# A change to a kernel

A Trainium2 kernel in raw Bass. Each change is traced through the code before it is run; then its result is given, and at the end why.

## The inputs

From the reference program:

~~~python
kernel_name = 'mk_metaformer_d2_conv_nhwc768_r2_d189d4'
~~~

The reference program's inputs, by name, type and shape:

~~~text
x: float32 [1, 32, 32, 384]
L0_conv_qkv_w: float32 [384, 1152]
L0_conv_qkv_b: float32 [1152]
L0_conv_proj_w: float32 [384, 384]
L0_conv_proj_b: float32 [384]
L0_conv_rel_pos_h: float32 [63, 32]
L0_conv_rel_pos_w: float32 [63, 32]
L0_ffn_Wr: float32 [384, 8]
L0_ffn_br: float32 [8]
L0_ffn_Wgu: float32 [8, 384, 768]
L0_ffn_bgu: float32 [8, 768]
L0_ffn_Wd: float32 [8, 384, 384]
L0_ffn_bd: float32 [8, 384]
L1_conv_w_qkv: float32 [640, 384]
L1_conv_w_out: float32 [384, 384]
L1_ffn_Wg_s: float32 [1, 384, 768]
L1_ffn_Wu_s: float32 [1, 384, 768]
L1_ffn_Wd_s: float32 [1, 768, 384]
L1_ffn_Wg_r: float32 [8, 384, 768]
L1_ffn_Wu_r: float32 [8, 384, 768]
L1_ffn_Wd_r: float32 [8, 768, 384]
L1_ffn_W_router: float32 [384, 8]
L1_ffn_expert_bias: float32 [8]
~~~

## The kernel

This version passes the check below. Parts that the changes do not touch are left out, as marked.

~~~python
from contextlib import ExitStack
import concourse.bass as bass
from concourse import mybir
F32 = mybir.dt.float32
F32R = mybir.dt.float32r
I32 = mybir.dt.int32
U32 = mybir.dt.uint32
ACT = mybir.ActivationFunctionType
ALU = mybir.AluOpType
AX = mybir.AxisListType
P = 128
GRID = 32
T = GRID * GRID
NT = T // P
C = 384
KC = C // P
D = 32
G = P // D
QK_SCALE = D ** -0.5
REL_SCALE = D ** 0.5
BANK = 512
HALF = T // BANK
WIN = 7
MASKED = -float(2 ** 100)
E = 8
TOP = 2
# ... lines 27 to 31 left out
        self.eng, self.sem, self.n, self.off = eng, sem, 0, None
# ... lines 33 to 47 left out
        self.layer, self.I, self.slots = layer, inner, slots
        self.IC = inner // P
        self.blocks = ROUTED_BLOCKS
        self.blocks_before = layer * ROUTED_BLOCKS
def build(nc, x, qkv_w, qk_b, v_b, proj_w, proj_b, rel_both, Wr0, br0, Wgu0, bgu0, Wd0, bd0,
          w_qkv1, w_out1, Wg_s, Wu_s, Wd_s, Wg_r, Wu_r, Wd_r, Wr1, br1, out):
    ctx = ExitStack()
    base = [nc.sbuf_base + (-nc.sbuf_base) % 64]
# ... lines 56 to 65 left out
    with ctx:
        def sem(name):
            return ctx.enter_context(nc.semaphore(name))
        X = sb("X", [P, NT, C])
        lane = base[0]
# ... lines 71 to 73 left out
        base[0] = lane + 4 * 4 * 2 * BANK
        XnT = sb("XnT", [P, KC, T])
        ident = sb("ident", [P, P])
        before = sb("before", [P, P])
# ... lines 78 to 115 left out
        end_i = [sb(f"end_i{n}", [P, 16], I32) for n in range(2)]
# ... lines 117 to 130 left out
        arena = base[0]
        STACK = 4 * G * T
        def at(name, shape, offset, dt=F32):
            size = 4
            for n in shape[1:]:
                size *= n
            assert arena + offset + size <= nc.sbuf_usable_end, (name, arena + offset + size, nc.sbuf_usable_end)
            return nc.alloc_sbuf_tensor_at(name, shape, dt, offset=arena + offset)
# ... lines 139 to 153 left out
        Wgu, Wd = [at("Wgu0", [P, 4, KC, 768], 0)], [at("Wd0", [P, 4, 3, C], 36864)]
# ... lines 155 to 161 left out
        KS.append([ks1, ks1])
        QA.append([at("QA10", [P, G, T], 108544, F32R), at("QA11", [P, G, T], STACK, F32R)])
        QB.append([at("QB10", [P, G, T], 0, F32R), at("QB11", [P, G, T], 2 * STACK, F32R)])
        q_part1 = at("q_part1", [P, KC, 2, T], 3 * STACK, F32R)
        expS3 = at("expS3", [P, 2, 2 * BANK], 3 * STACK)
        sum_exp3 = at("sum_exp3", [P, BANK], 132608)
        weighted_exp3 = at("weighted_exp3", [P, BANK], 132608 + 4 * BANK)
        exp_acc1 = at("exp_acc1", [P, 2, G, BANK], 73728)
        k_part1 = at("k_part1", [P, 2, T], 73728, F32R)
# ... lines 171 to 178 stand in the diff
        hid.append(at("hid1", [P, 2, I1], 55296 + 4 * 2 * I1))
        hidT.append(at("hidT1", [P, 2, I1 // P, P], 55296 + 4 * 4 * I1))
        shared_hidT = at("shared_hidT", [P, I1 // P, T], 82944)
        shared_gate = at("shared_gate", [P, 2, BANK], 107520)
        xn_hi = at("xn_hi", [P, KC, T], 111616, F32R)
        slot_gu, slot_d = 4 * KC * 2 * I1, 4 * (I1 // P) * C
        gu_hi = at("gu_hi", [P, KC, 2 * I1], slot_gu, F32R)
        gu_lo = at("gu_lo", [P, KC, 2 * I1], 2 * (slot_gu + slot_d), F32R)
# ... lines 187 to 197 stand in the diff
        assert base[0] <= arena, (base[0], arena)
        PS = ctx.enter_context(nc.psum_tensor("PS", [P, 8, BANK], F32))
        xn_rows = nc.dram_tensor("xn_rows", [T, C], F32, kind="Internal").ap()
        xs = nc.dram_tensor("block_rows_in", [ROUTED_BLOCKS * P, C], F32, kind="Internal").ap()
# ... lines 202 to 259 left out
        normalised = sem("normalised")
# ... lines 261 to 264 left out
        table_psum = sem("table_psum")
        index_ready = sem("index_ready")
        xn_stored = sem("xn_stored")
        xs_zeroed = sem("xs_zeroed")
# ... lines 269 to 276 stand in the diff
        gap_ready = sem("gap_ready")
        exp_gap = sem("exp_gap")
        picked_ready = sem("picked_ready")
        rank_psum = sem("rank_psum")
        tables_ready = sem("tables_ready")
        shared_in = sem("shared_in")
        xn_hi_ready = sem("xn_hi_ready")
        xn_lo_ready = sem("xn_lo_ready")
        gu_hi_ready = sem("gu_hi_ready")
        gu_lo_ready = sem("gu_lo_ready")
        shared_psum = sem("shared_psum")
        shared_silu = sem("shared_silu")
        shared_hid = sem("shared_hid")
        shared_y = sem("shared_y")
        shared_added = sem("shared_added")
        w_in = sem("w_in")
        xb_in = [[sem(f"xb_in{la}{n}") for n in range(4)] for la in range(2)]
        bT_psum = sem("bT_psum")
        bT_act = sem("bT_act")
# ... lines 296 to 303 left out
        y_stored = [[sem(f"y_stored{la}{n}") for n in range(2)] for la in range(2)]
        got_in = [sem(f"got_in{n}") for n in range(4)]
        added = sem("added")
        out_done = sem("out_done")
# ... lines 308 to 314 stand in the diff
            return 16 * sum(dmas[la][ch] for la in range(2) for ch in range(KC)
                            if (la, ch) <= (layer, c) and ch % 2 == c % 2)
        JOBS = [2 * KC * HALF + 16, (KC + 1) * HALF]
        def jobs(layer):
# ... lines 319 to 326 left out
            assert len(every) == JOBS[layer]
# ... lines 328 to 334 left out
        def job_number(layer, kind, a):
            last = max(n for n, j in enumerate(jobs(layer)) if j[0] == kind and j[1] <= a)
# ... lines 337 to 341 left out
        def units(layer):
            out = []
            for half in range(HALF):
                for kt in range(NT):
                    lo, hi = (0, NT - 1) if layer == 0 else (kt - 1, kt + 1)
                    lo, hi = max(lo, 4 * half), min(hi, 4 * half + 3)
                    if lo <= hi:
                        out.append((half, kt, (lo - 4 * half) * P, (hi + 1 - 4 * half) * P))
# ... lines 350 to 356 left out
        PV_BEFORE = [0, KC * U[0]]
        TILES = G * NT // HALF
        BLOCKS = KC * HALF
# ... lines 360 to 363 left out
        TAIL_CUTS = 4
# ... lines 365 to 402 left out
        def normalised_before(hb):
            return (BLOCKS - 1 + TAIL_CUTS) * (hb // BLOCKS) + hb % BLOCKS
# ... lines 405 to 433 left out
        def _(sp):
# ... lines 435 to 453 left out
            def place(dst, src, done):
                sp.dma_start(dst.bitcast(F32), src).then_inc(done, 16)
# ... lines 456 to 459 left out
            def place_direct(dst, src, kind, done):
                for g in range(G):
                    rows = src[D * g:D * g + D] if kind == "qk" else src[g:P:G]
# ... lines 463 to 487 left out
            def expert(e, slot):
                one = lambda w: w[bass.ds(e, 1)].rearrange("a k n -> (a k) n")
                sp.dma_start(Wgu[0][:, slot], one(Wgu0).rearrange("(k p) n -> p k n", p=P)).then_inc(w_in, 16)
                sp.dma_start(Wd[0][:, slot], one(Wd0).rearrange("(k p) n -> p k n", p=P)).then_inc(w_in, 16)
                sp.dma_start(bgu[:, slot, :], bgu0[bass.ds(e, 1)].rearrange("a n -> (a n)").partition_broadcast(P)).then_inc(w_in, 16)
                sp.dma_start(bd[:, slot, :], bd0[bass.ds(e, 1)].rearrange("a n -> (a n)").partition_broadcast(P)).then_inc(w_in, 16)
            def arrived(q):
                sp.wait_ge(w_in, q * W_LOAD[0])
# ... lines 496 to 499 left out
            def later_experts():
                m = moes[0]
                sp.wait_ge(tables_ready, 1)
                for q in range(m.slots, E):
                    done = sp.value_load(end_i[0][0:1, q:q + 1], min_val=1, max_val=m.blocks)
                    arrived(q)
                    sp.wait_ge(y_dve, done + m.blocks_before)
                    expert(q, q % m.slots)
            def routed_rows():
                m = moes[1]
                def load(b, place):
                    sp.dma_start(xb[:, place, :], xs[bass.ds(b * P, P), :]).then_inc(xb_in[1][place], 16)
                def step(b, place, more):
# ... lines 513 to 516 left out
                    sp.dma_start(ys[bass.ds(b * P, P), :], yb[:, place % 2, :]).then_inc(y_stored[1][place % 2], 16)
                sp.wait_ge(scattered, 16 * TOP * NT)
# ... lines 519 to 563 left out
            sp.wait_ge(sums_psum, BLOCKS)
# ... lines 565 to 583 left out
            for half in range(HALF):
                cols = slice(half * BANK, (half + 1) * BANK)
# ... lines 586 to 608 left out
            sp.wait_ge(sums_psum, 2 * BLOCKS)
# ... lines 610 to 620 left out
        def _(pool):
# ... lines 622 to 624 left out
            st.wait(pool.affine_select(out=ident[:, :], in_=ident[:, :], compare_op=ALU.not_equal, fill=1.0,
                                       base=0, pattern=[[-1, P]], channel_multiplier=1))
            pool.sem_inc(ident_ready, 1)
# ... lines 628 to 630 left out
            for g in range(G):
                rows = slice(D * g, D * g + D)
                st.wait(pool.tensor_scalar(relh_bd[rows, :, g], rel_t[rows, 0, :], REL_SCALE, None, ALU.mult))
                st.wait(pool.tensor_scalar(relw_bd[rows, :, g], rel_t[rows, 1, :], REL_SCALE, None, ALU.mult))
            window = bass.AP(relh_bd, 0, [[relh_bd[:, :, :].ap[0][0], P], [G, GRID], [G, GRID], [1, G]])
            first = relh_bd[:, 0:GRID, :].rearrange("p i (a g) -> p i a g", a=1).broadcast_to([P, GRID, GRID, G])
            st.wait(pool.tensor_tensor(rel_diff[:, :, :, :], window, first, ALU.subtract))
            pool.sem_inc(rel_ready, 1)
            st.wait(pool.memset(ones[:, :], 1.0))
            st.wait(pool.affine_select(out=before[:, :], in_=ones[:, :], compare_op=ALU.is_gt, fill=0.0,
                                       base=0, pattern=[[1, P]], channel_multiplier=-1))
            st.wait(pool.iota(iota_e[:, :], pattern=[[1, E]], base=0, channel_multiplier=0,
                              allow_small_or_imprecise_dtypes=True))
            st.wait(pool.iota(iota_blk[:, :], pattern=[[1, 32]], base=0, channel_multiplier=0,
                              allow_small_or_imprecise_dtypes=True))
            st.wait(pool.iota(thresholds[:, :], pattern=[[P, 8]], base=0, channel_multiplier=0,
                              allow_small_or_imprecise_dtypes=True))
            st.wait(pool.iota(token[:, :], pattern=[[P, NT]], base=0, channel_multiplier=1,
                              allow_small_or_imprecise_dtypes=True))
            st.wait(pool.memset(thresholds[:, 0:1], -1.0))
            pool.sem_inc(pool_const, 1)
            kc = key_const[:, :].rearrange("p (h w) -> p h w", w=GRID)
            st.wait(pool.memset(key_const[:, :], 0.0))
            st.wait(pool.affine_select(out=kc[D:2 * D], in_=kc[D:2 * D], compare_op=ALU.not_equal, fill=1.0,
                                       base=-(GRID - 1), pattern=[[1, GRID], [0, GRID]], channel_multiplier=1))
            st.wait(pool.affine_select(out=kc[2 * D:3 * D], in_=kc[2 * D:3 * D], compare_op=ALU.not_equal, fill=1.0,
                                       base=-(GRID - 1), pattern=[[0, GRID], [1, GRID]], channel_multiplier=1))
            pool.sem_inc(pool_const, 1)
            st.wait(pool.memset(mask_const[:, :], 0.0))
            mc = mask_const[:, :].rearrange("p (h w) -> p h w", w=GRID)
            for lo, hi, start, slope in ((0, 3, 0, 0), (3, 28, 0, 1), (28, 32, 25, 0)):
                n = hi - lo
                for rows, by_row in ((slice(D, 2 * D), True), (slice(2 * D, 3 * D), False)):
                    view = mc[rows, lo:hi, :] if by_row else mc[rows, :, lo:hi]
                    pat = (lambda s: [[s, n], [0, GRID]]) if by_row else (lambda s: [[0, GRID], [s, n]])
                    st.wait(pool.affine_select(out=view, in_=view, compare_op=ALU.is_ge, fill=MASKED,
                                               base=GRID - 1 - start, pattern=pat(-slope), channel_multiplier=-1))
                    st.wait(pool.affine_select(out=view, in_=view, compare_op=ALU.is_ge, fill=MASKED,
                                               base=start + WIN - 1 - (GRID - 1), pattern=pat(slope),
                                               channel_multiplier=1))
            pool.sem_inc(pool_const, 1)
            for layer in range(2):
# ... lines 673 to 682 left out
                if layer:
                    for half in range(HALF):
                        cols = slice(half * BANK, (half + 1) * BANK)
                        pool.wait_ge(job_dve, JOBS[0] + JOBS[1] // HALF * half + 1)
                        for dst, src in ((KS[1][0][0:D], k_part(1, 0, False)), (KS[1][0][3 * D:P], k_part(1, 0, True))):
                            for g in range(G):
                                pool.dma_start(dst[:, g, cols].bitcast(F32),
                                               src[D * g:D * g + D, cols].bitcast(F32)).then_inc(k_in[1] if half else k_early, 16)
# ... lines 691 to 710 left out
                def normalise(hb, cuts):
# ... lines 712 to 714 left out
                    for i in range(cuts):
                        pool.wait_ge(inverted, normalised_before(hb) + i + 1)
                        at_half = hb % HALF * BANK + i * n
                        pool.tensor_tensor(attT[:, hb // HALF % KC, at_half:at_half + n], weighted[:, i * n:(i + 1) * n],
                                           sums[:, i * n:(i + 1) * n], ALU.mult).then_inc(normalised, 1)
                def accumulate_windows(hb, v):
# ... lines 721 to 724 left out
                    if hb < BLOCKS + 2 and v == 0:
# ... lines 726 to 736 left out
                def gather_blocks():
                    pool.wait_ge(normalised, normalised_before(BLOCKS - 1) + TAIL_CUTS)
                    pool.iota(iota_low[:, :], pattern=[[1, P]], base=0, channel_multiplier=0,
                              allow_small_or_imprecise_dtypes=True).then_inc(low_ready, 1)
                    def load(b):
                        pool.indirect_dma_start(
                            xb[:, b % 4, :], None, xn_rows[:, :],
                            bass.IndirectOffsetOnAxis(ap=index[:, b:b + 1], axis=0)).then_inc(xb_in[0][b % 4], 16)
# ... lines 745 to 747 left out
                        load(b)
                    for b in range(m.blocks):
                        if b + 4 < m.blocks:
                            pool.wait_ge(bT_psum, m.blocks_before + b + 1)
# ... lines 752 to 771 stand in the diff
                        for t in range(NT):
                            pool.indirect_dma_start(
# ... lines 774 to 793 stand in the diff
                            accumulate_windows(hb, v)
                    if layer == 0:
                        for v in range(PER_HALF):
                            accumulate(hb, v)
                    if hb > BLOCKS * layer:
                        normalise(hb - 1, 1)
                normalise(BLOCKS * (layer + 1) - 1, TAIL_CUTS)
                pool.wait_ge(sums_psum, BLOCKS * (layer + 1))
# ... lines 802 to 807 left out
                for par in range(2):
                    pool.wait_ge(y_stored[layer][par], 16 * ((m.blocks + 1 - par) // 2))
                for t in range(NT):
                    if t >= 4 or layer:
                        pool.wait_ge(added, NT * layer + max(t - 3, 0))
                    for k in range(TOP):
                        pool.indirect_dma_start(
                            got[:, t % 4, k, :], None, ys[:, :],
                            bass.IndirectOffsetOnAxis(ap=row_i[:, k, t:t + 1], axis=0)).then_inc(got_in[t % 4], 16)
        @block.scalar
        def _(act):
            def ln_and_transposes(n):
                def root(half):
                    act.wait_ge(var_ready, 2 * n + half + 1)
                    tiles = slice(NT // 2 * half, NT // 2 * (half + 1))
                    act.activation(std[:, tiles], var_eps[:, tiles], ACT.Sqrt).then_inc(std_ready, 1)
                def copy(half, kc):
                    act.wait_ge(xT_psum, 6 * n + 3 * half + kc + 1)
                    act.activation(XnT[:, kc, half * BANK:(half + 1) * BANK], PS[:, 3 * half + kc, :],
                                   ACT.Copy).then_inc(xT_act, 1)
                root(0)
                for kc in range(KC):
                    copy(0, kc)
                root(1)
                copy(1, 0)
            for layer in range(2):
                if layer:
                    act.wait_ge(y_dve, ROUTED_BLOCKS)
                    for low in QB[1]:
                        act.activation(low[2 * D:P, :, :].rearrange("p g t -> p (g t)"),
                                       ones[2 * D:P, 0:1].broadcast_to([2 * D, G * T]), ACT.Copy, scale=0.0)
# ... lines 839 to 841 left out
                for n, (kind, a, b) in enumerate(jobs(layer)):
                    act.wait_ge(job_psum, JOBS[0] * layer + n + 1)
                    bank = job_bank(layer, n)
                    cols = slice(b * BANK, (b + 1) * BANK)
                    if kind == "q":
# ... lines 847 to 850 left out
                        else:
                            act.activation(q_part(1, a, False)[:, cols], PS[:, bank, :], ACT.Copy).then_inc(hi_act, 1)
                        continue
                    if kind == "k":
# ... lines 855 to 859 left out
                        else:
                            act.activation(k_part(1, a, False)[:, cols], PS[:, bank, :], ACT.Copy).then_inc(hi_act, 1)
                        continue
                    dst, src = rel_views(kind, False, a, bank)
                    act.activation(dst, src, ACT.Copy).then_inc(hi_act, 1)
                base = PV_BEFORE[layer]
                def copy_rows(c, half, pair):
# ... lines 867 to 873 left out
                    rows = 1 if layer == 0 else D
# ... lines 875 to 878 left out
                def unit_exp(c, unit, lo, hi, pair):
                    act.wait_ge(score_psum, unit * 2 + (2 * base + c * (2 * U[layer]) + pair + 1))
                    number = c * U[layer] + unit
                    if pair == 0 and layer:
                        if number >= 3:
                            hb, v = divmod(number - 3, PER_HALF1)
                            act.wait_ge(pv_done, base + number - 2)
                            act.wait_ge(summed_pool, added_through(BLOCKS + hb, v))
# ... lines 887 to 899 left out
                def copy_values(t):
                    act.wait_ge(v_psum, NT * layer + t + 1)
                    act.activation(V[:, t, 0:v_width], PS[:, 6 + t % 2, 0:v_width], ACT.Copy).then_inc(v_copied, 1)
                for t in range(VALUES_AHEAD[layer]):
                    copy_values(t)
                def buffers_free(hb):
                    if hb >= 2:
                        act.wait_ge(normalised, normalised_before(hb - 1))
                def copy_weighted(hb):
                    c, half = hb // HALF % KC, hb % HALF
                    act.wait_ge(pv_done, base + U[layer] * c + U[layer] // 2 * (half + 1))
                    buffers_free(hb)
                    act.activation(norm_buffers(hb)[1][:, :], PS[:, 6, :], ACT.Copy).then_inc(weighted_copied, 1)
                def copy_sums(hb):
                    act.wait_ge(sums_psum, hb + 1)
                    buffers_free(hb)
                    act.activation(norm_buffers(hb)[0][:, :], PS[:, 7, :], ACT.Copy).then_inc(sums_copied, 1)
# ... lines 917 to 924 left out
                for c in range(KC):
                    for unit, (half, kt, lo, hi) in enumerate(units(layer)):
# ... lines 927 to 932 left out
                        hb = BLOCKS * layer + HALF * c + half
# ... lines 934 to 937 left out
                copy_sums(BLOCKS * (layer + 1) - 1)
                copy_weighted(BLOCKS * (layer + 1) - 1)
                m = moes[layer]
                ln_and_transposes(2 * layer + 1)
                def round_weights(chunks):
                    act.wait_ge(shared_in, 16 * 3)
                    for f in chunks:
                        act.activation(chunk_of(gu_hi, f), chunk_of(shared_gu, f), ACT.Copy).then_inc(gu_hi_ready, 1)
                if layer:
                    round_weights(range(1))
                for half in range(HALF):
                    cols = slice(half * BANK, (half + 1) * BANK)
                    if layer:
                        if half:
                            act.wait_ge(xT_dve, 2 * (2 * layer + 2))
                        for kc in range(KC):
                            act.wait_ge(xT_act, 4 * (2 * layer + 1) + 3 + half)
                            act.activation(xn_hi[:, kc, cols], XnT[:, kc, cols], ACT.Copy).then_inc(xn_hi_ready, 1)
                    act.wait_ge(logits_psum, 2 * layer + half + 1)
                    act.activation(logits_t[0:E, cols], PS[0:E, 6 + half, :], ACT.Identity,
# ... lines 958 to 962 left out
                if layer:
                    round_weights(range(3, m.IC))
                o = m.blocks_before
                if layer:
                    for n in range(HALF * m.IC):
                        act.wait_ge(shared_psum, n + 1)
                        if n >= 2:
                            act.wait_ge(shared_hid, n - 1)
                        act.activation(shared_gate[:, n % 2, :], PS[:, 2 * (n % 3), :], ACT.Silu).then_inc(shared_silu, 1)
                act.activation(warm[:, :], ones[:, 0:1], ACT.Silu if layer else ACT.Sigmoid)
                def copy_xT(b, par):
# ... lines 974 to 980 stand in the diff
                    else:
                        act.wait_ge(pre_dve, b + 1)
                    if not (isinstance(b, int) and b < 2):
                        act.wait_ge(hid_done, b + (o - 1))
                    if layer:
                        act.activation(gated[layer][:, par, 0:m.I], flat(3 * par, 3)[:, 0:m.I], ACT.Silu).then_inc(gate_act, 1)
                    else:
                        act.activation(gated[layer][:, par, 0:m.I], pre[:, par, 0:m.I], ACT.Sigmoid, scale=ALPHA).then_inc(gate_act, 1)
                def copy_hT(b, par):
# ... lines 990 to 992 left out
                    act.activation(hidT[layer][:, par, 0:3].rearrange("p k n -> p (k n)"),
                                   PS[:, 3 * par, 0:3 * P], ACT.Copy).then_inc(hT_copied, 1)
                def step(b, place, more):
                    par = place % 2
                    copy_hT(b, par)
                    if more >= 2:
                        copy_xT(b + 2, par)
                    if more >= 1:
# ... lines 1001 to 1006 left out
        def _(dve):
            st = Steps(dve, dve_step)
            def normalise(n, half, eps):
                tiles = range(NT // 2 * half, NT // 2 * (half + 1))
                ts = slice(tiles[0], tiles[-1] + 1)
# ... lines 1012 to 1017 left out
                for t in tiles:
                    dve.tensor_scalar(Xn[:, t, :], X[:, t, :], mv[:, t, 0:1], rstd[:, t:t + 1],
                                      ALU.subtract, ALU.mult).then_inc(xn_ready, 1)
            def copy_transposes(n):
                for kc in (1, 2):
                    dve.wait_ge(xT_psum, 6 * n + 3 + kc + 1)
                    dve.tensor_copy(XnT[:, kc, BANK:2 * BANK], PS[:, 3 + kc, :]).then_inc(xT_dve, 1)
# ... lines 1025 to 1029 left out
            for layer in range(2):
# ... lines 1031 to 1038 left out
                for n, (kind, a, b) in enumerate(jobs(layer)):
                    bank = job_bank(layer, n)
                    cols = slice(b * BANK, (b + 1) * BANK)
                    dve.wait_ge(hi_act, JOBS[0] * layer + n + 1)
                    if kind in ("q", "k"):
                        column = a if kind == "q" else KC + a
                        bias = qk_bias[:, column:column + 1] if layer == 0 else 0.0
                        part = q_part if kind == "q" else k_part
                        dve.scalar_tensor_tensor(part(layer, a, True)[:, cols], PS[:, bank, :], bias,
                                                 part(layer, a, False)[:, cols].bitcast(F32), ALU.add,
                                                 ALU.subtract).then_inc(job_dve, 1)
                    else:
                        dst, src = rel_views(kind, True, a, bank)
                        hi, _ = rel_views(kind, False, a, bank)
                        dve.tensor_tensor(dst, src, hi.bitcast(F32), ALU.subtract).then_inc(job_dve, 1)
# ... lines 1054 to 1129 left out
                if layer:
                    for half in range(HALF):
                        cols = slice(half * BANK, (half + 1) * BANK)
                        for kc in range(KC):
                            dve.wait_ge(xn_hi_ready, KC * half + kc + 1)
                            dve.tensor_tensor(xn_lo[kc][:, cols], XnT[:, kc, cols], xn_hi[:, kc, cols].bitcast(F32),
                                              ALU.subtract).then_inc(xn_lo_ready, 1)
# ... lines 1137 to 1145 left out
                dve.tensor_tensor(gap[:, :], top8[:, :, 1], top8[:, :, 0], ALU.subtract).then_inc(gap_ready, 1)
# ... lines 1147 to 1157 left out
                def hidden_tile(n):
                    half, f = n // m.IC, n % m.IC
                    dve.wait_ge(shared_silu, n + 1)
                    dve.tensor_tensor(shared_hidT[:, f, half * BANK:(half + 1) * BANK], shared_gate[:, n % 2, :],
                                      PS[:, 2 * (n % 3) + 1, :], ALU.mult).then_inc(shared_hid, 1)
# ... lines 1163 to 1181 left out
                st.wait(dve.tensor_tensor(start_row[:, :], blk_cum[3][:, :], blk_cum[0][:, :], ALU.subtract))
                st.wait(dve.tensor_scalar(start_row[:, :], start_row[:, :], float(P), None, ALU.mult))
                st.wait(dve.tensor_tensor(place[:, :, :], tile_cum[3][:, :, :], tile_cum[0][:, :, :], ALU.subtract))
# ... lines 1185 to 1194 left out
                else:
                    pairs = TOP * NT
                    st.wait(dve.tensor_scalar(row_high[:, :, :], row_f[:, :, :], 1.0 / P, (P - 1.0) / (2 * P), ALU.mult, ALU.subtract))
                    st.wait(dve.tensor_scalar(row_high[:, :, :], row_high[:, :, :], float(3 * 2 ** 22), None, ALU.add))
                    st.wait(dve.tensor_scalar(row_high[:, :, :], row_high[:, :, :], float(3 * 2 ** 22), None, ALU.subtract))
# ... lines 1200 to 1223 left out
                dve.sem_inc(tables_ready, 1)
# ... lines 1225 to 1228 left out
                if layer:
                    for n in range(3, HALF * m.IC):
# ... lines 1231 to 1237 left out
                def hidden(b, par):
                    I = m.I
                    if layer:
# ... lines 1241 to 1243 left out
                        dve.tensor_tensor(hid[layer][:, par, 0:I], gated[layer][:, par, 0:I], flat(3 * par, 3)[:, I:2 * I],
                                          ALU.mult).then_inc(hid_done, 1)
                        return
                    q = dve.value_load(ord_i[layer][0:1, bass.ds(b, 1)], min_val=0, max_val=E - 1)
                    dve.wait_ge(gu_psum, b + 1)
                    s = q % m.slots
                    dve.wait_ge(w_in, (q + 1) * W_LOAD[layer])
                    st.wait(dve.tensor_tensor(pre[:, par, 0:2 * I], flat(3 * par, 2)[:, 0:2 * I],
                                              bgu[:, bass.ds(s, 1), :].rearrange("p a n -> p (a n)"), ALU.add))
                    st.wait(dve.tensor_scalar(pre[:, par, 0:I], pre[:, par, 0:I], LIMIT, None, ALU.min))
                    dve.tensor_scalar(pre[:, par, I:2 * I], pre[:, par, I:2 * I], LIMIT, -LIMIT, ALU.min, ALU.max).then_inc(pre_dve, 1)
# ... lines 1255 to 1257 left out
                    st.wait(dve.tensor_tensor(gated[layer][:, par, I:2 * I], gated[layer][:, par, 0:I], pre[:, par, 0:I], ALU.mult))
                    dve.scalar_tensor_tensor(hid[layer][:, par, 0:I], pre[:, par, I:2 * I], 1.0, gated[layer][:, par, I:2 * I],
                                             ALU.add, ALU.mult).then_inc(hid_done, 1)
                def copy_y(b, par):
                    if layer == 0:
                        q = dve.value_load(ord_i[layer][0:1, bass.ds(b, 1)], min_val=0, max_val=E - 1)
                    dve.wait_ge(y_psum, b + (o + 1))
                    if not (isinstance(b, int) and b < 2):
                        dve.wait_ge(y_stored[layer][par], b * 8 - 8 * par)
                    if layer:
                        dve.tensor_copy(yb[:, par, :], PS[:, 7, 0:C]).then_inc(y_dve, 1)
# ... lines 1269 to 1281 stand in the diff
                with dve.Fori(0, TURNS) as i:
                    if layer == 0:
                        st.enter(i, 12)
                    for n in range(4):
                        step(i * 4 + (FIRST + n), (FIRST + n) % 4, 4)
                if layer == 0:
                    st.leave(TURNS)
                for b in range(LAST, m.blocks):
                    step(b, b % 4, m.blocks - 1 - b)
# ... lines 1291 to 1305 left out
        def _(pe):
# ... lines 1307 to 1310 left out
            def run_jobs(layer, first, end):
                pe.wait_ge(wq_in[layer], 16)
                for n, (kind, a, b) in list(enumerate(jobs(layer)))[first:end]:
# ... lines 1314 to 1318 left out
                    if kind in ("q", "k"):
# ... lines 1320 to 1322 left out
                        for kc in range(KC):
                            last = pe.matmul(PS[:, bank, :], Wqkv[layer][:, kc, col:col + P], XnT[:, kc, b * BANK:(b + 1) * BANK],
                                             start=kc == 0, stop=kc == KC - 1)
# ... lines 1326 to 1349 left out
            def router(layer, half):
# ... lines 1351 to 1356 left out
                last.then_inc(logits_psum, 1)
            for layer in range(2):
# ... lines 1359 to 1383 left out
                def max_piece(hb, i):
# ... lines 1385 to 1394 left out
                    else:
                        if i == 0:
                            pe.wait_ge(nmax_act, 2 * hb)
                            if layer:
                                pe.wait_ge(nmax_dve, 2 * (hb - BLOCKS))
# ... lines 1400 to 1417 left out
                def scores(c, u, pair):
                    half, kt, lo, hi = units(layer)[u]
                    use = 2 * (PV_BEFORE[layer] + U[layer] * c + u) + pair
                    if u % (U[layer] // 2) == 0:
                        pe.wait_ge(nmax_act, 2 * (BLOCKS * layer + HALF * c + half) + pair + 1)
# ... lines 1423 to 1521 left out
                for t in range(NT):
                    pe.wait_ge(normalised, (BLOCKS - 1 + TAIL_CUTS) * layer + (BLOCKS - 1 if t < NT // HALF else BLOCKS + t - NT // HALF))
# ... lines 1524 to 1544 left out
                def table():
                    pairs = TOP * NT
                    for n in range(pairs):
                        if n % 4 == 0:
                            pe.wait_ge(hot_ready, n // 4 + 1)
                        last = pe.matmul(PS[:, 7, 2 * P:2 * P + m.blocks + 1], low_hot[:, n, :], high_hot[:, n, :],
# ... lines 1551 to 1559 left out
                else:
                    for n in range(HALF * m.IC):
                        half, f = n // m.IC, n % m.IC
                        cols = slice(half * BANK, (half + 1) * BANK)
                        pe.wait_ge(xn_lo_ready, KC * (half + 1))
                        pe.wait_ge(gu_lo_ready, f + 1)
                        if n >= 3:
                            pe.wait_ge(shared_hid, n - 2)
                        for up in range(2):
                            hidden = slice(up * m.I + f * P, up * m.I + (f + 1) * P)
                            products = [(w[:, kc, hidden], rows[:, cols]) for kc in range(KC) for w, rows in
                                        ((gu_hi, xn_hi[:, kc]), (gu_hi, xn_lo[kc]), (gu_lo, xn_hi[:, kc]))]
                            for i, (w, rows) in enumerate(products):
                                last = pe.matmul(PS[:, 2 * (n % 3) + up, :], w, rows, start=i == 0, stop=i == len(products) - 1)
                        last.then_inc(shared_psum, 1)
                        if n == 1:
                            ranks()
                pe.wait_ge(tables_ready, layer + 1)
                def transpose_x(b, place):
# ... lines 1579 to 1584 stand in the diff
                starts = list(range(0, 2 * m.I, BANK))
                def gate_up(b, par, columns):
# ... lines 1587 to 1600 stand in the diff
                    pe.wait_ge(hid_done, b + (o + 1))
                    for i in range(m.IC):
                        last = pe.transpose(PS[:, 3 * par + i // 3, (i % 3) * P:(i % 3 + 1) * P],
                                            hid[layer][:, par, i * P:(i + 1) * P], ident[:, :])
                    last.then_inc(hT_psum, 1)
                def down(b, par):
                    per = 2 if layer else 1
                    q = pe.value_load(ord_i[layer][0:1, bass.ds(b, 1)], min_val=0, max_val=E - 1)
                    pe.wait_ge(hT_copied, b * per + (per + layer * ROUTED_BLOCKS))
                    if layer:
                        pe.wait_ge(wd_in, (q + 1) * 16)
                    if not (isinstance(b, int) and b == 0):
                        pe.wait_ge(y_dve, b + o)
                    s = q % m.slots
                    for i in range(m.IC):
                        last = pe.matmul(PS[:, 7, 0:C], hidT[layer][:, par, i, :], Wd[layer][:, bass.ds(s, 1), i, :],
                                         start=i == 0, stop=i == m.IC - 1)
                    last.then_inc(y_psum, 1)
                def step(b, place, more):
                    par = place % 2
                    if more >= 1:
                        gate_up(b + 1, 1 - par, starts[:-1])
                    transpose_h(b, par)
                    if more >= 2:
                        transpose_x(b + 2, (place + 2) % 4)
                    if more >= 1:
# ... lines 1627 to 1631 left out
                if layer:
                    pe.wait_ge(shared_hid, HALF * m.IC)
                all_blocks(pe, step)
                if layer:
                    for t in range(NT):
                        if t >= 3:
                            pe.wait_ge(shared_added, t - 2)
                        for f in range(m.IC):
                            last = pe.matmul(PS[:, 3 + t % 3, 0:C], shared_hidT[:, f, t * P:(t + 1) * P], shared_d[:, f, :],
                                             start=f == 0, stop=f == m.IC - 1)
# ... lines 1642 to 1670 left out
~~~

## The check

Each version is built for the chip and then run in the instruction-level simulator with its race detector on. The run must end, and the outputs must be finite and agree with the reference within bounds. A version can fail by a data race, a semaphore race, a deadlock, NaN or inf, wrong values, a read of memory that it has not written, or a refusal by the build. The simulator fills memory that was never written with NaN and refuses most reads of bytes that still belong to an earlier tile.

## Change 1, to the kernel above

~~~diff
--- before.py
+++ after.py
@@ -171,8 +171,8 @@
         Wqkv.append(at("Wqkv1", [P, KC, C + 2 * P], 124928))
         Wproj.append(at("Wproj1", [P, KC, C], 128000))
         I1 = moes[1].I
-        Wgu.append(at("Wgu1", [P, 2, KC, 2 * I1], 0))
-        Wd.append(at("Wd1", [P, 2, I1 // P, C], 36864))
+        Wgu.append(at("Wgu1", [P, 2, 2, KC, 2 * I1], 0, F32R))
+        Wd.append(at("Wd1", [P, 2, I1 // P, C], 107520))
         shared_gu = at("shared_gu", [P, KC, 2 * I1], 55296)
         shared_d = at("shared_d", [P, I1 // P, C], 73728)
         gated.append(at("gated1", [P, 2, I1], 55296))
@@ -187,11 +187,19 @@
         assert 2 * 4 * T <= slot_d
         xn_lo = [at(f"xn_lo{kc}", [P, T], 2 * slot_gu + slot_d + 4 * T * kc, F32R) for kc in range(2)]
         xn_lo.append(at("xn_lo2", [P, T], 123904, F32R))
+        low_step = (arena + 4 * KC * 2 * I1 - lane) // 4
+        Wgu_low = nc.alloc_sbuf_tensor_at("Wgu_low", [P, 2, low_step], F32R, offset=lane)
+        low_slot = [nc.alloc_sbuf_tensor_at(f"low_slot{n}", [P, KC, 2 * I1], F32R, offset=lane + 4 * n * low_step) for n in range(2)]
+        raw = [nc.alloc_sbuf_tensor_at("raw0", [P, KC, I1], F32, offset=lane + 4 * KC * 2 * I1),
+               nc.alloc_sbuf_tensor_at("raw1", [P, KC, I1], F32, offset=arena - 4 * KC * I1 - 1024)]
+        xbT_low = at("xbT_low", [P, 2, KC, P], 128000, F32R)
         base[0] = shared_base
         got = nc.alloc_sbuf_tensor_at("got", [P, 4, TOP, C], F32, offset=shared_base)
         xb = sb("xb", [P, 4, C])
         xbT = sb("xbT", [P, 2, KC, P])
+        xbT_high = nc.alloc_sbuf_tensor_at("xbT_high", [P, 2, KC, P], F32R, offset=base[0] - 4 * 2 * KC * P)
         yb = sb("yb", [P, 2, C])
+        assert base[0] <= arena - 4 * KC * I1 - 1024
         low_hot = sb("low_hot", [P, TOP * NT, P], F32R)
         high_hot = sb("high_hot", [P, TOP * NT, ROUTED_BLOCKS + 1], F32R)
         iota_low = sb("iota_low", [P, P])
@@ -269,8 +277,12 @@
         zero_ready = sem("zero_ready")
         rows_ready = sem("rows_ready")
         scattered = sem("scattered")
-        wgu_in = sem("wgu_in")
+        wgu_split = sem("wgu_split")
         wd_in = sem("wd_in")
+        raw_in = [sem(f"raw_in{n}") for n in range(2)]
+        high_done = sem("high_done")
+        bT_low = sem("bT_low")
+        slot_free = sem("slot_free")
         logits_psum = sem("logits_psum")
         logits_act = sem("logits_act")
         route_psum = sem("route_psum")
@@ -308,7 +320,7 @@
         block = ctx.enter_context(nc.Block())
         A_DMAS = [[17, 7, 6], [8, 9, 8]]
         B_DMAS = [[16, 4, 4], [4, 4, 4]]
-        W_LOAD = [16 * 4, 16 * 2]
+        W_LOAD = [16 * 4, 2]
         PARTS_STORED = KC - 1
         K_DMAS = 2 * G
         def placed(dmas, layer, c):
@@ -752,20 +764,36 @@
                             load(b + 4)
                         pool.wait_ge(y_dve, m.blocks_before + b + 1)
                         pool.dma_start(ys[b * P:(b + 1) * P, :], yb[:, b % 2, :]).then_inc(y_stored[0][b % 2], 16)
-                def load_gate_up(e, slot):
-                    for n, w in enumerate((Wg_r, Wu_r)):
-                        pool.dma_start(Wgu[1][:, slot, :, n * m.I:(n + 1) * m.I],
-                                       w[bass.ds(e, 1)].rearrange("a (k p) n -> p (a k) n", p=P)).then_inc(wgu_in, 16)
+                def load_raw(q, part):
+                    pool.dma_start(raw[part][:, :, :], (Wg_r, Wu_r)[part][q].rearrange("(k p) n -> p k n", p=P)).then_inc(raw_in[part], 16)
+                def split(q, part):
+                    cols = slice(part * m.I, (part + 1) * m.I)
+                    high = Wgu[1][:, q % 2, 0, :, cols]
+                    low = low_slot[q % 2][:, :, cols]
+                    pool.wait_ge(raw_in[part], 16 * (q + 1))
+                    pool.tensor_copy(high, raw[part][:, :, :]).then_inc(high_done, 1)
+                    pool.wait_ge(high_done, 2 * q + part + 1)
+                    pool.tensor_tensor(low, raw[part][:, :, :], high.bitcast(F32), ALU.subtract).then_inc(wgu_split, 1)
+                def split_and_load(q):
+                    for part in range(2):
+                        split(q, part)
+                        if q + 1 < E:
+                            pool.wait_ge(wgu_split, 2 * q + part + 1)
+                            load_raw(q + 1, part)
                 def load_down(e, slot):
                     pool.dma_start(Wd[1][:, slot], Wd_r[bass.ds(e, 1)].rearrange("a (k p) n -> p (a k) n", p=P)).then_inc(wd_in, 16)
                 def shared_low_parts():
-                    load_gate_up(0, 0)
-                    load_down(0, 0)
+                    pool.wait_ge(normalised, normalised_before(2 * BLOCKS - 1) + TAIL_CUTS)
+                    load_raw(0, 1)
                     for f in range(m.IC):
                         pool.wait_ge(gu_hi_ready, f + 1)
                         pool.tensor_tensor(chunk_of(gu_lo, f), chunk_of(shared_gu, f), chunk_of(gu_hi, f).bitcast(F32),
                                            ALU.subtract).then_inc(gu_lo_ready, 1)
                 def scatter_rows():
+                    pool.wait_ge(logits_psum, 2 * HALF)
+                    pool.wait_ge(xn_hi_ready, KC * HALF)
+                    pool.wait_ge(xn_lo_ready, KC * HALF)
+                    load_raw(0, 0)
                     pool.wait_ge(rows_ready, 1)
                     pool.wait_ge(xs_zeroed, 16)
                     for k in range(TOP):
@@ -774,20 +802,26 @@
                                 xs[:, :], bass.IndirectOffsetOnAxis(ap=row_i[:, k, t:t + 1], axis=0),
                                 Xn[:, t, :], None).then_inc(scattered, 16)
                 def expert_weights():
-                    pool.wait_ge(wgu_in, W_LOAD[1])
+                    pool.wait_ge(scattered, 16 * TOP * NT)
+                    split_and_load(0)
+                    pool.wait_ge(shared_psum, HALF * m.IC)
+                    pool.wait_ge(shared_hid, HALF * m.IC)
+                    load_down(0, 0)
                     pool.wait_ge(wd_in, 16)
-                    pool.wait_ge(shared_psum, HALF * m.IC)
-                    load_gate_up(1, 1)
                     load_down(1, 1)
+                    split_and_load(1)
                     pool.wait_ge(tables_ready, 2)
-                    with pool.Fori(m.slots, E) as q:
-                        done = pool.value_load(end_i[1][0:1, bass.ds(q, 1)], min_val=1, max_val=m.blocks)
-                        pool.wait_ge(wgu_in, q * W_LOAD[1])
+                    for q in range(2, E):
+                        done = pool.value_load(end_i[1][0:1, q:q + 1], min_val=1, max_val=m.blocks)
                         pool.wait_ge(gu_psum, done + m.blocks_before)
-                        load_gate_up(q, q % m.slots)
-                        pool.wait_ge(wd_in, q * 16)
+                        pool.sem_inc(slot_free, 1)
+                        pool.wait_ge(slot_free, 2 * q - 3)
+                        split_and_load(q)
+                        pool.wait_ge(wd_in, 16 * q)
                         pool.wait_ge(y_dve, done + m.blocks_before)
-                        load_down(q, q % m.slots)
+                        pool.sem_inc(slot_free, 1)
+                        pool.wait_ge(slot_free, 2 * q - 2)
+                        load_down(q, q % 2)
                 for hb in range(BLOCKS * layer, BLOCKS * (layer + 1)):
                     if layer:
                         for v in range(PER_HALF1):
@@ -974,7 +1008,7 @@
                     act.wait_ge(bT_psum, b + (o + 1))
                     if not (isinstance(b, int) and b < 2):
                         act.wait_ge(gu_psum, b + (o - 1))
-                    act.activation(xbT[:, par].rearrange("p k n -> p (k n)"), PS[:, 6, 0:C], ACT.Copy).then_inc(bT_act, 1)
+                    act.activation((xbT_high if layer else xbT)[:, par].rearrange("p k n -> p (k n)"), PS[:, 6, 0:C], ACT.Copy).then_inc(bT_act, 1)
                 def gate(b, par):
                     if layer:
                         act.wait_ge(gu_psum, b + (o + 1))
@@ -1269,13 +1303,22 @@
                     else:
                         dve.tensor_tensor(yb[:, par, :], PS[:, 7, 0:C],
                                           bd[:, bass.ds(q % m.slots, 1), :].rearrange("p a n -> p (a n)"), ALU.add).then_inc(y_dve, 1)
+                def low_xT(b, par):
+                    dve.wait_ge(bT_act, b + (o + 1))
+                    dve.tensor_tensor(xbT_low[:, par, :, :].rearrange("p k n -> p (k n)"), PS[:, 6, 0:C],
+                                      xbT_high[:, par, :, :].rearrange("p k n -> p (k n)").bitcast(F32), ALU.subtract).then_inc(bT_low, 1)
                 def step(b, place, more):
                     par = place % 2
                     if layer:
                         copy_hT(b, par)
+                        if more >= 2:
+                            low_xT(b + 2, par)
                     if more >= 1:
                         hidden(b + 1, 1 - par)
                     copy_y(b, par)
+                if layer:
+                    low_xT(0, 0)
+                    low_xT(1, 1)
                 hidden(0, 0)
                 for b in range(FIRST):
                     step(b, b, 4)
@@ -1579,6 +1622,8 @@
                     pe.wait_ge(xb_in[layer][place], b * 4 + (16 - 4 * place))
                     if not (isinstance(b, int) and b == 0):
                         pe.wait_ge(bT_act, b + o)
+                        if layer:
+                            pe.wait_ge(bT_low, b)
                     for kc in range(KC):
                         last = pe.transpose(PS[:, 6, kc * P:(kc + 1) * P], xb[:, place, kc * P:(kc + 1) * P], ident[:, :])
                     last.then_inc(bT_psum, 1)
@@ -1587,14 +1632,22 @@
                     q = pe.value_load(ord_i[layer][0:1, bass.ds(b, 1)], min_val=0, max_val=E - 1)
                     if columns[0] == 0:
                         pe.wait_ge(bT_act, b + (o + 1))
-                        pe.wait_ge(wgu_in if layer else w_in, (q + 1) * W_LOAD[layer])
+                        if layer:
+                            pe.wait_ge(bT_low, b + 1)
+                        pe.wait_ge(wgu_split if layer else w_in, (q + 1) * W_LOAD[layer])
                     s = q % m.slots
                     for lo in columns:
                         n = min(BANK, 2 * m.I - lo)
-                        for kc in range(KC):
-                            last = pe.matmul(PS[:, 3 * par + lo // BANK, 0:n], xbT[:, par, kc, :],
-                                             Wgu[layer][:, bass.ds(s, 1), kc, lo:lo + n],
-                                             start=kc == 0, stop=kc == KC - 1)
+                        if layer:
+                            high = lambda kc: Wgu[1][:, bass.ds(s, 1), 0, kc, lo:lo + n]
+                            low = lambda kc: Wgu_low[:, bass.ds(s, 1), kc * 2 * m.I + lo:kc * 2 * m.I + lo + n]
+                            products = [(rows[:, par, kc, :], w(kc)) for kc in range(KC) for rows, w in
+                                        ((xbT_high, high), (xbT_high, low), (xbT_low, high))]
+                        else:
+                            products = [(xbT[:, par, kc, :], Wgu[0][:, bass.ds(s, 1), kc, lo:lo + n]) for kc in range(KC)]
+                        for i, (rows, w) in enumerate(products):
+                            last = pe.matmul(PS[:, 3 * par + lo // BANK, 0:n], rows, w,
+                                             start=i == 0, stop=i == len(products) - 1)
                     if columns[-1] == starts[-1]:
                         last.then_inc(gu_psum, 1)
                 def transpose_h(b, par):
~~~

### Trace

**1. Diff, hunk by hunk.**
- Hunk 1: `Wgu1` becomes `[P, 2, 2, KC, 2*I1]` F32R at 0; `Wd1` moves to 107520.
- Hunk 2: adds `Wgu_low`, `low_slot`, `raw`, `xbT_low`, `xbT_high` as aliases at fixed offsets, plus an assert.
- Hunk 3: drops `wgu_in`; adds `wgu_split`, `raw_in`, `high_done`, `bT_low`, `slot_free`.
- Hunk 4: `W_LOAD[1]` becomes 2.
- Hunks 5 and 6: Pool loads raw experts, splits them into high and low, and unrolls the expert loop.
- Hunk 7: ScalarE writes `xbT_high` in layer 1.
- Hunk 8: VectorE adds `low_xT`, which reads PSUM bank 6.
- Hunks 9 and 10: TensorE waits on `bT_low` and sums three products per kc.

**2. Sizes.** The old `Wgu1` took 2·4·3·2·I1 = 36864 bytes, the start of the old `Wd1`, so I1 = 768, `m.IC` = 6 and `slot_gu` = 18432. `slot_d` is 4·6·384 = 9216.

The new `Wgu1` spans 0..73728, but every access uses third index 0. Expert slot 0 is 0..18432 and slot 1 is 36864..55296. The holes are `gu_hi` (18432..36864) and `shared_gu`/`gu_lo`, later `gated1`, `hid1`, `hidT1` (55296..73728). Nothing writes the holes through `Wgu1`.

**3. Does slot 1 hit a live buffer?** `xn_lo0` and `xn_lo1` lie at 46080..54272, inside slot 1. `split_and_load(1)` is the first writer there and comes after `pool.wait_ge(shared_psum, HALF * m.IC)`, or 12, when the last shared matmul has read them. This closes.

**4. `Wd1`.** It covers 107520..125952, over `shared_gate` (107520..111616), `xn_hi` (to 123904) and part of `xn_lo2`. `load_down(0, 0)` follows both `shared_psum` 12 and `shared_hid` 12. The first covers TensorE's reads of `xn_hi` and `xn_lo`; the second covers VectorE's reads of `shared_gate`. VectorE's earlier read of `xn_hi` is covered by `xn_lo_ready` in `scatter_rows`. `shared_hidT` ends at 107520, so the later shared down projection is untouched.

**5. `xbT_low`.** 128000 + 2·3·128·4 gives 131072, over `Wproj1` and the tail of `Wqkv1`. Its first writer, `low_xT(0, 0)`, waits for `bT_act`, which follows a TensorE transpose queued after the projection. By the Trainium skill's TensorE page, matmuls complete in program order, so those weights are finished with.

**6. Low slots.** `low_step*4` is arena + 18432 − lane, so `low_slot[1]` starts at arena + 18432, exactly the `gu_hi` bytes. It is first written in `split_and_load(1)`, after `shared_psum`. Slot 0 is lane..lane+18432: the 16384-byte lane plus the first 2048 bytes of `XnT`.

The names in the lane stand in left-out lines. If `Xn` lives there, the scatter reads it, and `pool.wait_ge(scattered, 16 * TOP * NT)` precedes `split_and_load(0)`. TensorE reads `Wgu_low[:, ds(s,1), kc*2*m.I+lo : ...]`: step `low_step`, inner layout kc-major with 1536 columns, the same as `low_slot`. Both slots agree.

**7. `raw0`.** It is lane+18432..lane+27648, inside `XnT` (lane+16384..lane+28672). Its first DMA follows `logits_psum` 4, `xn_hi_ready` 6 and `xn_lo_ready` 6, which cover the printed late readers: router, ScalarE and VectorE. Could these waits deadlock Pool? VectorE emits `xn_lo` ahead of the routing that leads to `rows_ready`, which Pool awaited already, so the added waits are earlier events.

**8. `raw1`.** It is arena−10240..arena−1024. The assert keeps `xb`, `xbT` and `yb` below it. `low_hot`, `high_hot` and `iota_low` may lie under it; `table()` and `gather_blocks`, their printed users, appear to be the layer-0 branches. The attention buffers under it are released by `normalised` 9·1+5+4 = 18 and by `pool.wait_ge(sums_psum, BLOCKS * (layer + 1))`. Which names end in these bytes is left out, and so is the buffer that zeroes `xs`.

**9. Split pipeline by hand.**
- q=0, part 0: wait `raw_in[0]` 16; copy gives `high_done` 1; wait 1; subtract gives `wgu_split` 1; wait 1; load expert 1 into `raw0`.
- q=0, part 1: `high_done` 2, `wgu_split` 2.
- q=3, part 1: `raw_in[1]` 64, `high_done` 8, `wgu_split` 8.
- q=7: `raw_in` 128, `wgu_split` 16, no further load.

TensorE waits for (q+1)·2: 2 for expert 0, 16 for expert 7. One DMA at a time is in flight per `raw_in` semaphore, so no partial counts mix. The GPSIMD rule that consecutive Pool instructions are no barrier is met by the `high_done` wait.

**10. Slot reuse.** For q=2, `gu_psum` reaching `done` protects high and low slot 0, since all three products precede `gu_psum`. `slot_free` becomes 1 and is waited at 2·2−3 = 1; then 2 at 2·2−2. For q=7 the values are 11 and 12. `end_i[1][0:1, q:q+1]` uses the same index as the old loop.

Does the wait on `y_dve` hold back a split that TensorE needs? Expert q is already split at that point, as its load was already issued in the removed loop, and the following block's gate matmul comes before `down`. The order of dependencies is unchanged.

**11. Bank 6 and the x tiles.** `low_xT(b)` reads bank 6 after `bT_act`, so ScalarE and VectorE do not read it together. `transpose_x(b)` waits for `bT_low` ≥ b, so block b−1's residual is done before overwriting: b=1 waits 1, b=2 waits 2, b=22 waits 22.

`xbT_low[par]` for b+2 is written after `bT_act` of b+2, which waited `gu_psum` for block b, its last reader. `xbT_high[par]` is rewritten only after transpose b+2, which needed `bT_low` b+2, so VectorE's read for block b is over.

**12. Loop order.** VectorE runs `low_xT(0)`, `low_xT(1)`, `hidden(0)`, then per step `copy_hT(b)`, `low_xT(b+2)`, `hidden(b+1)`. TensorE step 0 runs gate_up(1) first columns (`bT_low` 2, available), transpose_h(0), transpose_x(2), then gate_up(1) last columns. `low_xT(2)` needs transpose_x(2) and ScalarE's copy; neither needs `hidden(1)`. A middle step is the same with registers. The last two steps have `more` 1 and 0 and skip it on both sides. No cycle appears.

**13. Operands.** Pool touches only SBUF. `low_xT` has one PSUM input. Both matmul operands in layer 1 are F32R tensors written by engines as F32R; PSUM groups stay within 512 columns, with start at i=0 and stop at i=8. `xbT_high` sits 3072 bytes below the end of `xbT`, exactly over it, as `yb` is allocated after. The lambdas are consumed within their own `lo` trip. high·high + high·low + low·high keeps all but the low·low term.

**14. Forecast.** No printed line shows a fault. The riskiest new access is the write of `low_slot[0]` over the lane, closed by the `scattered` wait; next is `raw1`, closed by `normalised` and `sums_psum`, with some owners of those bytes unseen. A pass is expected; a race on an unseen alias is the main residual risk.

Verdict before the run: it passes the check (chance of passing: 74 in 100).

### Result

The version read memory that it had not written, or went out of bounds.

~~~text
RuntimeError: Attempt to read data for sbuf tensor Wgu_low_165 (id: 122) accessed memory that's potentially conflicting with
  - low_slot0_166 (line 192, 
~~~

## Trying a fix

The message refuses a read through `Wgu_low_165`, because the bytes are held by `low_slot0_166`, the name from line 192; the rest of the message is cut. Both names start at `lane`. `split` writes the residual through `low = low_slot[q % 2][:, :, cols]`, while `gate_up` reads it through `Wgu_low[:, bass.ds(s, 1), ...]`. Equal addresses, as step 6 of the trace computes them, do not make one tensor: the bytes still belong to the name that wrote them. The line that adds `low_slot` set this off, and `low_slot1` would fail alike. A repair has to write and read through one name. The read needs a slot chosen at run time, which only `Wgu_low` offers, so the write moves there. `xbT_high`, `xbT_low`, `raw` and `Wgu1` are each written and read under their own names.

~~~diff
--- before.py
+++ after.py
@@ -190,5 +190,4 @@
         low_step = (arena + 4 * KC * 2 * I1 - lane) // 4
         Wgu_low = nc.alloc_sbuf_tensor_at("Wgu_low", [P, 2, low_step], F32R, offset=lane)
-        low_slot = [nc.alloc_sbuf_tensor_at(f"low_slot{n}", [P, KC, 2 * I1], F32R, offset=lane + 4 * n * low_step) for n in range(2)]
         raw = [nc.alloc_sbuf_tensor_at("raw0", [P, KC, I1], F32, offset=lane + 4 * KC * 2 * I1),
                nc.alloc_sbuf_tensor_at("raw1", [P, KC, I1], F32, offset=arena - 4 * KC * I1 - 1024)]
@@ -770,5 +769,5 @@
                     cols = slice(part * m.I, (part + 1) * m.I)
                     high = Wgu[1][:, q % 2, 0, :, cols]
-                    low = low_slot[q % 2][:, :, cols]
+                    low = Wgu_low[:, q % 2, 0:KC * 2 * m.I].rearrange("p (k n) -> p k n", n=2 * m.I)[:, :, cols]
                     pool.wait_ge(raw_in[part], 16 * (q + 1))
                     pool.tensor_copy(high, raw[part][:, :, :]).then_inc(high_done, 1)
~~~

The first 4608 elements of a `Wgu_low` slot, cut into 3 rows of 1536, are the bytes `low_slot` named, so every address, wait and count stays, and writer and reader share one name. The risk is that `Wgu_low` spans much live memory between its slots; that is harmless if ownership follows the bytes written. Left-out owners under `raw1` or the lane could still show a second fault. A pass is likelier than not. Chance of passing: 80 in 100.

The patched version was refused by the build.

~~~text
DOES NOT COMPILE: (TensorTensor: I-1329)Source Kernel "kernel:"File "kernel.py",line 775 [INTERNAL_ERROR] [NCC_IBIR228] State buffer allocation failed: total size of tensors that need to be allocated in state buffer to execute I-1329 exceeds state buffer per-partition capacity.
Total accessed bytes per partition: 246792
Tensor details:
raw0_166: 9216 Bytes per Partition and total of: 1179648 Bytes in SB
Wgu1_150: 73728 Bytes per Partition and total of: 9437184 Bytes in SB
Wgu_low_165: 163840 Bytes per Partition and total of: 20971520 Bytes in SB
SB partition size: 229376
[cut]
~~~

### A second try, on top of the first

The build stopped the patched version, so the run does not show whether the ownership fault is gone; the patch fell short on size. Message, last part cut: one TensorTensor names `raw0` (9216 bytes per partition), `Wgu1` (73728) and `Wgu_low` (163840). These sum to 246784, the message says 246792, and a partition has 229376. The three meet in the subtraction of `split`. The first patch replaced an 18432-byte `low_slot` by `Wgu_low`, whose two steps of 81920 bytes are counted whole. A repair has to keep one name for writer and reader, yet bring the tensors that each instruction names within a partition. Subtracting in place in `raw`, then copying to `Wgu_low`, gives totals of 82944 and 173056. Flattening `Wgu_low` and ending it where slot 1 ends would also fit, but needs new register arithmetic in every read.

~~~diff
--- before.py
+++ after.py
@@ -772,6 +772,8 @@
                     pool.wait_ge(raw_in[part], 16 * (q + 1))
                     pool.tensor_copy(high, raw[part][:, :, :]).then_inc(high_done, 1)
-                    pool.wait_ge(high_done, 2 * q + part + 1)
-                    pool.tensor_tensor(low, raw[part][:, :, :], high.bitcast(F32), ALU.subtract).then_inc(wgu_split, 1)
+                    pool.wait_ge(high_done, 4 * q + 2 * part + 1)
+                    pool.tensor_tensor(raw[part][:, :, :], raw[part][:, :, :], high.bitcast(F32), ALU.subtract).then_inc(high_done, 1)
+                    pool.wait_ge(high_done, 4 * q + 2 * part + 2)
+                    pool.tensor_copy(low, raw[part][:, :, :]).then_inc(wgu_split, 1)
                 def split_and_load(q):
                     for part in range(2):
~~~

Each instruction of `split` now fits a partition, and the residual is still rounded once, when it is written as F32R. `high_done` rises by two per part: waits 1 and 2 for the first, 31 and 32 for the last. `wgu_split` still ends at 16, and the next load into `raw` waits for the copy. The main risk is that the wide `Wgu_low`, or a left-out owner under `raw1` or the lane, shows a fault in the simulator. Chance of passing: 76 in 100.

The patched version passed the check.

The run confirms the pair of patches: one name cures the mismatch, and the in-place subtraction keeps `raw`, `Wgu1` and `Wgu_low` out of one instruction. The split itself is kept. Each part costs one more Pool instruction and wait, and the next load into `raw` starts only after the copy. No run tested the first patch's renaming alone in the simulator. The patched version was not run on a chip.

## Why change 1 failed

The deciding rule for the first fault is the stated check's own: most reads of bytes that still belong to an earlier tile are refused, as this one was. Before the change, layer 1 wrote and read its gate and up weights under the single name `Wgu[1]`, so the rule was met.

The second fault has a rule of the build. It adds up the whole per-partition sizes of the State Buffer tensors that one instruction names, not the bytes that it touches, and refuses a total above the partition. A wide alias is therefore counted with the memory between its slots. The old layer 1 had no such split instruction for the routed experts' weights, and the subtraction as changed named only the narrow `low_slot` for its output.

A chip should not be harmed by the first mismatch: the addresses are the same, and `wgu_split` orders the Pool write before the matmul. The passing pair of patches puts the same residual at the same addresses, so it satisfies the simulator and the build and mends nothing that a chip would meet.

The trace in hindsight. Step 6 went wrong. It compared the read of `Wgu_low` with the layout of `low_slot` and closed with "Both slots agree", as though matching addresses were enough. A search of the changed lines for a write to `Wgu_low` finds none. With the check's words about bytes that belong to an earlier tile, that showed the refusal before the run.

Step 13 is false on the same point: it says that the layer 1 operands were "written by engines as F32R", which holds for `low_slot` but for nothing named `Wgu_low`. Step 14 closed the write of `low_slot[0]` with the `scattered` wait. That wait protects the old contents of the lane and says nothing about the later read under another name. Its opening sentence, "No printed line shows a fault", is false as well.

The size refusal was not in the failing version; the first patch brought it in. Its forecast saw that `Wgu_low` spans much live memory, but weighed only ownership and not the size that the build counts. The patched version answers both. The address arithmetic of step 6 and the counts of step 9 hold; the repair changes only the `high_done` counts of step 9.

To carry over. When a change gives the same bytes more than one tensor name, for instance a wide tensor over narrower aliases so that a register-held slot can be indexed, check that the bytes are written under the tensor name that the later read uses. Equal addresses and layouts should satisfy the chip but do not satisfy this simulator. Then add up the full sizes of the tensors that each instruction names, since the build counts a wide alias whole.
